# A change to a kernel

A Trainium2 kernel in raw Bass. Each change is traced through the code before it is run; then its result is given, and at the end why.

## The inputs

From the reference program:

~~~python
kernel_name = 'mk_seq_preln_d1_jaxref_r8_c0f5d7'
_drawn_inputs = setup_inputs
def setup_inputs(seed: int=0):
    np.random.seed(seed)
    _w = jnp.asarray
    def _L0_attn_setup():
        import jax, jax.numpy as jnp
        import numpy as np
        EPS = 1e-08
        def log_g(x):
            return jnp.where(x >= 0, jnp.log(jax.nn.relu(x) + 0.5 + EPS), -jax.nn.softplus(-x) + EPS)
        key = jax.random.key(seed)
        k_x, k_w = jax.random.split(key)
        B, S, D, H = (8, 512, 128, 128)
        x_t = jax.random.normal(k_x, (B, S, D), dtype=jnp.float32)
        std = np.sqrt(2.0 / (5.0 * (3 * H)))
        W = jax.random.normal(k_w, (3 * H, D), dtype=jnp.float32) * std
        return {'x_t': x_t, 'W': W}
    _L0_attn_in = _L0_attn_setup()
    def _L0_ffn_setup():
        import jax, jax.numpy as jnp
        import numpy as np
        B, S, D, E, F = (2, 256, 128, 8, 512)
        key = jax.random.key(seed)
        k1, k2, k3, k4 = jax.random.split(key, 4)
        x = jax.random.normal(k1, (B, S, D), dtype=jnp.float32)
        gate_w = jax.random.normal(k2, (E, D), dtype=jnp.float32) * 0.02
        w1 = jax.random.normal(k3, (E, D, F), dtype=jnp.float32) * 0.02
        w2 = jax.random.normal(k4, (E, F, D), dtype=jnp.float32) * 0.02
        return {'x': x, 'gate_w': gate_w, 'w1': w1, 'w2': w2}
    _L0_ffn_in = _L0_ffn_setup()
    _d = {'L0_attn_x_t': _L0_attn_in['x_t'], 'L0_attn_W': _L0_attn_in['W'], 'L0_ffn_gate_w': _L0_ffn_in['gate_w'], 'L0_ffn_w1': _L0_ffn_in['w1'], 'L0_ffn_w2': _L0_ffn_in['w2']}
    _x0 = _d['L0_attn_x_t']
    _d['L0_attn_x_t'] = jax.random.normal(jax.random.fold_in(jax.random.key(seed), 1), (16, 256, 128), dtype=_x0.dtype)
    del _x0
    return _d
def setup_inputs(seed=0):
    import zlib
    import numpy as np
    out = dict(_drawn_inputs(seed))
    spreads = {}
    factors = {}
    for name, (base, spread) in spreads.items():
        noise = np.random.default_rng([zlib.crc32(name.encode()), seed]).standard_normal(out[name].shape)
        drawn = base * np.exp(spread * noise) if base else spread * noise
        out[name] = jnp.asarray(drawn.astype(out[name].dtype))
    for name, factor in factors.items():
        out[name] = (out[name] * factor).astype(out[name].dtype)
    return out
~~~

## The kernel

This version passes the check below.

~~~python
import concourse.bass as bass
from concourse import mybir
from contextlib import ExitStack
def build_gru_and_routed_ffn(nc, x_in, W_in, gate_w_in, w1_in, w2_in, out):
    f32, bf16, i32 = mybir.dt.float32, mybir.dt.bfloat16, mybir.dt.int32
    ALU, ACT, AX = mybir.AluOpType, mybir.ActivationFunctionType, mybir.AxisListType
    P = 128
    B, S, D = x_in.shape
    H = W_in.shape[0] // 3
    E, _, F = w1_in.shape
    T = B * S
    NT = T // P
    BT = 4
    N = BT * P
    NB = NT // BT
    FC = F // P
    NS = NT + E - 1
    GROUP = 3
    NG = NS // GROUP
    RING = 6
    REGION = T + P
    NO_TOKEN = 2 * T
    LN_EPS, EPS = 1e-5, 1e-8
    x_tiles = x_in.rearrange("b s d -> (b s) d").rearrange("(n p) d -> p n d", p=P)
    out_rows = out.rearrange("b s d -> (b s) d")
    rows = nc.dram_tensor("rows_by_expert", (E * REGION, D + 1), f32, kind="Internal").ap()
    ctx = ExitStack()
    with ctx:
        def sb(name, shape, dt=f32):
            return ctx.enter_context(nc.sbuf_tensor(name, shape, dt))
        def sem(name):
            return ctx.enter_context(nc.semaphore(name))
        ident = sb("ident", [P, P])
        ones = sb("ones", [P, P], bf16)
        before = sb("before", [P, P], bf16)
        neg_half = sb("neg_half", [P, BT])
        ln_eps = sb("ln_eps", [P, BT])
        eps = sb("eps", [P, 1])
        scan_ones = sb("scan_ones", [P, E])
        prefer_first = sb("prefer_first", [P, E])
        region_at = sb("region_at", [P, E])
        slot_no = sb("slot_no", [1, NS])
        filler = sb("filler", [P, D + 1])
        W_nat = sb("W_nat", [P, 3, D])
        WT = sb("WT", [P, 3, H])
        gw_nat = sb("gw_nat", [E, D])
        gw_sum = sb("gw_sum", [E, 1])
        gw_mean = sb("gw_mean", [E, 1])
        gw_cen = sb("gw_cen", [E, D])
        gwT = sb("gwT", [P, E])
        w1 = sb("w1", [P, E * F])
        w1h = sb("w1h", [P, E * F], bf16)
        w1l = sb("w1l", [P, E * F], bf16)
        w2 = sb("w2", [P, E * FC * D])
        x = sb("x", [P, NT, D])
        row = sb("row", [P, NT, D + 1])
        st = sb("st", [P, 2, BT, 6])
        mv = sb("mv", [P, 2, BT, 2])
        ve = sb("ve", [P, 2, BT])
        rstd = sb("rstd", [P, NB, BT])
        xn = sb("xn", [P, 2, BT, D])
        xnT = sb("xnT", [P, 2, N])
        L = sb("L", [P, 2, 3, N])
        G = sb("G", [P, 2, N])
        ls = sb("ls", [P, 2, 3, N])
        nd = sb("nd", [P, 2, N])
        sp = sb("sp", [P, 2, N])
        FS = sb("FS", [P, 2, 2, N])
        val = sb("val", [P, 2, N])
        h = sb("h", [P, 2, N])
        lg_x = sb("lg_x", [P, NB, BT, E])
        lg_h = sb("lg_h", [P, BT, E])
        lg = sb("lg", [P, BT, E])
        best = sb("best", [P, BT])
        tied = sb("tied", [P, BT, E])
        pref = sb("pref", [P, BT, E])
        bestp = sb("bestp", [P, BT])
        O = sb("O", [P, 2, BT, E], bf16)
        Osum = sb("Osum", [P, E])
        run = sb("run", [P, NB + 1, E], bf16)
        placed = sb("placed", [P, BT, E])
        sel = sb("sel", [P, BT, E])
        place = sb("place", [P, 2, BT], i32)
        n_f = sb("n_f", [1, E])
        n_up = sb("n_up", [1, E], i32)
        nt_i = sb("nt_i", [1, E], i32)
        nt = sb("nt", [1, E])
        cs = sb("cs", [1, E])
        fill_f = sb("fill_f", [1, E])
        fill_at = sb("fill_at", [1, E], i32)
        past = sb("past", [1, NS, E])
        past_nt = sb("past_nt", [1, NS, E])
        e_of = sb("e_of", [1, NS])
        base = sb("base", [1, NS])
        in_e = sb("in_e", [1, NS])
        e_row = sb("e_row", [1, NS])
        at_f = sb("at_f", [1, NS])
        slot_at = sb("slot_at", [1, NS], i32)
        slot_w = sb("slot_w", [1, NS], i32)
        xg = [sb(f"xg{n}", [P, D + 1]) for n in range(NS)]
        st2 = sb("st2", [P, NS, 6])
        mv2 = sb("mv2", [P, NS, 2])
        ve2 = sb("ve2", [P, NS])
        rstd2 = sb("rstd2", [P, NS])
        xn2 = sb("xn2", [P, 3, D])
        xh = sb("xh", [P, 3, P], bf16)
        xl = sb("xl", [P, 3, P], bf16)
        hid = sb("hid", [P, 3, F])
        yo = [sb(f"yo{k}", [P, D]) for k in range(RING)]
        T1 = ctx.enter_context(nc.psum_tensor("T1", [P, 512], f32))
        T2 = ctx.enter_context(nc.psum_tensor("T2", [P, 512], f32))
        gates = [ctx.enter_context(nc.psum_tensor(f"gates{k}", [P, 3, N], f32)) for k in range(2)]
        PU = [gates[0][:, k, :] for k in range(3)]
        PY = [gates[1][:, k, 0:D] for k in range(3)]
        PX = [T1[:, 0:P], T2[:, 0:P]]
        names = """ident_zero ident_done before_one before_done pool_consts dve_consts W_loaded gw_loaded w1_loaded
        w2_loaded gw_steps gw_centred WT_ready WT_sb stats ve_done rstd_done norm xT_ready xT_sb gates_done absd expd
        lnd ls_done nd_done ad_done spe_done sp_done logF_done F_done g_done v_done scan_done hb_ready x2_done
        lg_x_ready lg_x_done lg_ready route onehot placed_done run_done rank_ready place_done w1h_done w1l_done
        n_ready table fillers_ready slots_ready fillers_stored stats2 aggr2 ve2_done rstd2_done norm2 xg_turned
        xh_done xl_done up_done gelu_done down_done y_done""".split()
        s = {n: sem(n) for n in names}
        x_loaded = [sem(f"x_loaded{b}") for b in range(NB)]
        rows_scattered = [sem(f"rows_scattered{q}") for q in range(2)]
        rows_loaded = [sem(f"rows_loaded{g}") for g in range(NG)]
        scattered = [sem(f"scattered{k}") for k in range(RING)]
        def wait(eng, name, value):
            if type(value) is not int or value > 0:
                eng.wait_ge(s[name] if type(name) is str else name, value)
        def is_block(b):
            return 0 <= b < NB
        STEPS = range(-3, NB + 2)
        FFN_STEPS = range(-6, NS + 4)
        def is_slot(n):
            return 0 <= n < NS
        block = ctx.enter_context(nc.Block())
        @block.sync
        def _(sp):
            sp.dma_start(x[:, 0:BT, :], x_tiles[:, 0:BT, :]).then_inc(x_loaded[0], 16)
            sp.dma_start(W_nat[:], W_in.rearrange("(g p) d -> p g d", p=P)).then_inc(s["W_loaded"], 16)
            sp.dma_start(gw_nat[:], gate_w_in).then_inc(s["gw_loaded"], 16)
            for b in range(1, NB):
                sp.dma_start(x[:, b * BT:(b + 1) * BT, :], x_tiles[:, b * BT:(b + 1) * BT, :]).then_inc(x_loaded[b], 16)
            sp.dma_start(w1[:].rearrange("p (e f) -> p e f", e=E), w1_in.rearrange("e d f -> d e f")).then_inc(s["w1_loaded"], 16)
            sp.dma_start(w2[:].rearrange("p (e c d) -> p e c d", e=E, c=FC),
                         w2_in.rearrange("e (c p) d -> p e c d", p=P)).then_inc(s["w2_loaded"], 16)
            sp.wait_ge(s["fillers_ready"], 1)
            for e in range(E):
                at = sp.value_load(fill_at[0:1, e:e + 1], min_val=e * REGION, max_val=e * REGION + T)
                sp.dma_start(rows[bass.ds(at, P), :], filler[:]).then_inc(s["fillers_stored"], 16)
            sp.wait_ge(s["slots_ready"], 1)
            sp.wait_ge(s["fillers_stored"], 16 * E)
            for q in range(2):
                sp.wait_ge(rows_scattered[q], 16 * NT // 2)
            for n in range(NS):
                at = sp.value_load(slot_at[0:1, n:n + 1], min_val=0, max_val=E * REGION - P)
                sp.dma_start(xg[n][:], rows[bass.ds(at, P), :]).then_inc(rows_loaded[n // GROUP], 16)
        @block.gpsimd
        def _(pool):
            pool.memset(ident[:], 0.0).then_inc(s["ident_zero"], 1)
            pool.memset(before[:], 1.0).then_inc(s["before_one"], 1)
            pool.memset(neg_half[:], -0.5)
            pool.memset(ln_eps[:], LN_EPS)
            pool.memset(filler[:], 0.0)
            pool.wait_ge(s["ident_zero"], 1)
            pool.affine_select(out=ident[:], in_=ident[:], compare_op=ALU.not_equal, fill=1.0, base=0,
                               pattern=[[-1, P]], channel_multiplier=1).then_inc(s["ident_done"], 1)
            pool.iota(prefer_first[:], [[-1, E]], base=E, channel_multiplier=0, allow_small_or_imprecise_dtypes=True)
            pool.iota(region_at[:], [[REGION, E]], base=0, channel_multiplier=0, allow_small_or_imprecise_dtypes=True)
            pool.iota(slot_no[:], [[1, NS]], base=0, channel_multiplier=0, allow_small_or_imprecise_dtypes=True)
            pool.iota(row[:, :, D:D + 1].rearrange("p t a -> p (t a)").bitcast(i32), [[P, NT]], base=0, channel_multiplier=1)
            pool.wait_ge(s["before_one"], 1)
            pool.affine_select(out=before[:], in_=before[:], compare_op=ALU.is_gt, fill=0.0, base=0,
                               pattern=[[1, P]], channel_multiplier=-1).then_inc(s["pool_consts"], 1)
            pool.wait_ge(s["pool_consts"], 1)
            pool.iota(filler[:, D:D + 1].bitcast(i32), [[0, 1]], base=NO_TOKEN, channel_multiplier=0).then_inc(s["pool_consts"], 1)
            last_row = pool.to_reg(E * REGION - 1)
            last_token = pool.to_reg(T - 1)
            def scatter_rows(b, t0, t1):
                for t in range(t0, t1):
                    pool.indirect_dma_start(rows, bass.IndirectOffsetOnAxis(place[:, b % 2, t:t + 1], 0), row[:, b * BT + t, :],
                                            None, bounds_check=last_row, oob_is_err=False).then_inc(rows_scattered[b % 2], 16)
            for i in STEPS:
                if is_block(b := i - 1):
                    wait(pool, "F_done", b + 1)
                    pool.tensor_tensor(G[:, b % 2], G[:, b % 2], FS[:, b % 2, 1], ALU.add).then_inc(s["g_done"], 1)
                if is_block(b := i):
                    wait(pool, "ls_done", b + 1)
                    wait(pool, "logF_done", b - 1)
                    pool.tensor_tensor(nd[:, b % 2], ls[:, b % 2, 0], ls[:, b % 2, 1], ALU.subtract).then_inc(s["nd_done"], 1)
                if is_block(b := i - 2):
                    wait(pool, "place_done", b + 1)
                    scatter_rows(b, 0, 1)
                if is_block(b := i + 3):
                    q = b % 2
                    wait(pool, "stats", 2 * b + 2)
                    pool.tensor_tensor(ve[:, q], mv[:, q, :, 1], ln_eps[:], ALU.add).then_inc(s["ve_done"], 1)
                    wait(pool, "ve_done", b + 1)
                    pool.tensor_tensor(rstd[:, b], ve[:, q], neg_half[:], ALU.pow).then_inc(s["rstd_done"], 1)
                if is_block(b := i - 2):
                    scatter_rows(b, 1, BT)
            for n in FFN_STEPS:
                if is_slot(n - 4):
                    r = (n - 4) % RING
                    pool.wait_ge(s["y_done"], n - 3)
                    pool.indirect_dma_start(out_rows, bass.IndirectOffsetOnAxis(xg[n - 4][:, D:D + 1].bitcast(i32), 0), yo[r][:],
                                            None, bounds_check=last_token, oob_is_err=False).then_inc(scattered[r], 16)
                if (n + 6) % GROUP == 0 and is_slot(n + 6):
                    g = (n + 6) // GROUP
                    c = slice(g * GROUP, (g + 1) * GROUP)
                    wait(pool, "aggr2", g + 1)
                    pool.tensor_tensor(ve2[:, c], mv2[:, c, 1], ln_eps[:, 0:GROUP], ALU.add).then_inc(s["ve2_done"], 1)
                    wait(pool, "ve2_done", g + 1)
                    pool.tensor_tensor(rstd2[:, c], ve2[:, c], neg_half[:, 0:GROUP], ALU.pow).then_inc(s["rstd2_done"], 1)
            for r in range(RING):
                pool.wait_ge(scattered[r], 16 * ((NS - 1 - r) // RING + 1))
        @block.scalar
        def _(act):
            act.preload_act_table_set("natural_log_exp_and_others")
            act.wait_ge(s["WT_ready"], 1)
            act.activation(WT[:].rearrange("p g h -> p (g h)"), T1[:, 0:3 * H], ACT.Copy)
            act.activation(gwT[:], T1[:, 3 * H:3 * H + E], ACT.Copy).then_inc(s["WT_sb"], 1)
            act.wait_ge(s["dve_consts"], 1)
            for i in STEPS:
                if is_block(b := i + 2):
                    wait(act, "xT_ready", b + 1)
                    wait(act, "gates_done", b - 1)
                    act.activation(xnT[:, b % 2], T2[:], ACT.Copy).then_inc(s["xT_sb"], 1)
                if is_block(b := i + 1):
                    q = b % 2
                    wait(act, "gates_done", b + 1)
                    wait(act, "ls_done", b - 1)
                    act.activation(L[:, q, 2], gates[q][:, 2, :], ACT.Relu, scale=-1.0)
                    act.activation(L[:, q, 0:2], gates[q][:, 0:2, :], ACT.Abs).then_inc(s["absd"], 1)
                    wait(act, "v_done", b - 1)
                    act.activation(G[:, q], gates[q][:, 2, :], ACT.Relu)
                    wait(act, "absd", b + 1)
                    act.activation(L[:, q], L[:, q], ACT.Exp, scale=-1.0).then_inc(s["expd"], 1)
                if is_block(b := i):
                    q = b % 2
                    wait(act, "ad_done", b + 1)
                    act.activation(sp[:, q], sp[:, q], ACT.Exp, scale=-1.0).then_inc(s["spe_done"], 1)
                    wait(act, "spe_done", b + 1)
                    act.activation(sp[:, q], sp[:, q], ACT.Ln, bias=1.0).then_inc(s["sp_done"], 1)
                if is_block(b := i + 1):
                    q = b % 2
                    wait(act, "expd", b + 1)
                    act.activation(L[:, q], L[:, q], ACT.Ln, bias=1.0).then_inc(s["lnd"], 1)
                if is_block(b := i):
                    q = b % 2
                    wait(act, "logF_done", b + 1)
                    wait(act, "scan_done", b - 1)
                    act.activation(FS[:, q], ls[:, q, 1:3], ACT.Exp, bias=eps[:, 0:1]).then_inc(s["F_done"], 1)
                if i == NB - 1:
                    act.wait_ge(s["w1_loaded"], 16)
                if i >= NB - 1:
                    for c in ([0], [1, 2], [3])[i - NB + 1]:
                        c4 = slice(c * E * F // 4, (c + 1) * E * F // 4)
                        act.activation(w1h[:, c4], w1[:, c4], ACT.Copy).then_inc(s["w1h_done"], 1)
            act.preload_act_table_set("gelu_and_others")
            for n in FFN_STEPS:
                if is_slot(n):
                    wait(act, "up_done", n + 1)
                    wait(act, "down_done", n - 2)
                    act.activation(hid[:, n % 3], PU[n % 3], ACT.Gelu).then_inc(s["gelu_done"], 1)
                if is_slot(m := n + 2):
                    wait(act, "xg_turned", m + 1)
                    wait(act, "up_done", m - 2)
                    act.activation(xh[:, m % 3], PX[m % 2], ACT.Copy).then_inc(s["xh_done"], 1)
        @block.vector
        def _(dve):
            dve.memset(ones[:], 1.0)
            dve.memset(eps[:], EPS)
            dve.memset(scan_ones[:], 1.0)
            dve.memset(run[:, 0], 0.0).then_inc(s["dve_consts"], 1)
            dve.wait_ge(s["gw_loaded"], 16)
            dve.tensor_reduce(gw_sum[:], gw_nat[:], AX.X, ALU.add).then_inc(s["gw_steps"], 1)
            dve.wait_ge(s["gw_steps"], 1)
            dve.tensor_scalar(gw_mean[:], gw_sum[:], 1.0 / D, None, ALU.mult).then_inc(s["gw_steps"], 1)
            dve.wait_ge(s["gw_steps"], 2)
            dve.tensor_scalar(gw_cen[:], gw_nat[:], gw_mean[:, 0:1], None, ALU.subtract).then_inc(s["gw_centred"], 1)
            routed = [0]
            def after(ins):
                routed[0] += 1
                ins.then_inc(s["route"], 1)
                dve.wait_ge(s["route"], routed[0])
            def tiles_of(ap):
                return ap.unsqueeze(1).to_broadcast([P, BT, E])
            def experts_of(ap):
                return ap.unsqueeze(2).to_broadcast([P, BT, E])
            def link(ins):
                routed[0] += 1
                ins.then_inc(s["route"], 1)
            def linked():
                dve.wait_ge(s["route"], routed[0])
            for i in STEPS:
                a, routing = i - 1, is_block(i - 1)
                if is_block(b := i):
                    q = b % 2
                    wait(dve, "lnd", b + 1)
                    dve.scalar_tensor_tensor(ls[:, q].rearrange("p g n -> p (g n)"),
                                             gates[q][:].rearrange("p g n -> p (g n)"), 0.0,
                                             L[:, q].rearrange("p g n -> p (g n)"), ALU.min, ALU.subtract).then_inc(s["ls_done"], 1)
                if is_block(b := i - 1):
                    q = b % 2
                    wait(dve, "g_done", b + 1)
                    dve.scalar_tensor_tensor(val[:, q], FS[:, q, 0], 1.0, G[:, q], ALU.subtract, ALU.mult).then_inc(s["v_done"], 1)
                if is_block(b := i + 2):
                    wait(dve, "lg_x_ready", b + 1)
                    dve.tensor_copy(lg_x[:, b], T2[:, 0:BT * E].rearrange("p (t e) -> p t e", t=BT)).then_inc(s["lg_x_done"], 1)
                if is_block(b := i - 1):
                    q = b % 2
                    wait(dve, "v_done", b + 1)
                    for n in range(N // S):
                        c = slice(n * S, (n + 1) * S)
                        ins = dve.tensor_tensor_scan(h[:, q, c], FS[:, q, 0, c], val[:, q, c], 0.0, ALU.mult, ALU.subtract)
                    ins.then_inc(s["scan_done"], 1)
                if is_block(b := i + 3):
                    wait(dve, x_loaded[b], 16)
                    for t in range(BT):
                        ins = dve.bn_stats(st[:, b % 2, t], x[:, b * BT + t])
                    ins.then_inc(s["stats"], 1)
                if is_block(b := i):
                    wait(dve, "nd_done", b + 1)
                    dve.tensor_scalar(sp[:, b % 2].bitcast(i32), nd[:, b % 2].bitcast(i32), 0x7FFFFFFF, None, ALU.bitwise_and).then_inc(s["ad_done"], 1)
                if is_block(b := i + 3):
                    wait(dve, "stats", 2 * b + 1)
                    for t in range(BT):
                        ins = dve.bn_aggr(mv[:, b % 2, t], st[:, b % 2, t])
                    ins.then_inc(s["stats"], 1)
                if is_block(b := i - 1):
                    c = slice(b * BT, (b + 1) * BT)
                    wait(dve, "hb_ready", b + 1)
                    dve.tensor_tensor(row[:, c, 0:D], x[:, c, :], T1[:].rearrange("p (t d) -> p t d", t=BT), ALU.add).then_inc(s["x2_done"], 1)
                if routing:
                    wait(dve, "lg_ready", a + 1)
                    link(dve.tensor_tensor(lg_h[:], T2[:, BT * E:2 * BT * E].rearrange("p (t e) -> p t e", t=BT),
                                           experts_of(rstd[:, a]), ALU.mult))
                    linked()
                    link(dve.tensor_tensor(lg[:], lg_x[:, a], lg_h[:], ALU.add))
                if is_block(b := i):
                    q = b % 2
                    wait(dve, "sp_done", b + 1)
                    dve.scalar_tensor_tensor(ls[:, q, 1], nd[:, q], 0.0, sp[:, q], ALU.min, ALU.subtract).then_inc(s["logF_done"], 1)
                if routing:
                    linked()
                    link(dve.tensor_reduce(best[:], lg[:], AX.X, ALU.max))
                if is_block(b := i + 3):
                    wait(dve, "rstd_done", b + 1)
                    wait(dve, "xT_ready", b - 1)
                for t in range(BT):
                    if is_block(b := i + 3):
                        ins = dve.tensor_scalar(xn[:, b % 2, t], x[:, b * BT + t], mv[:, b % 2, t, 0:1], rstd[:, b, t:t + 1],
                                                ALU.subtract, ALU.mult)
                        if t == BT - 1:
                            ins.then_inc(s["norm"], 1)
                    if routing and t == 0:
                        linked()
                        link(dve.tensor_tensor(tied[:], lg[:], experts_of(best[:]), ALU.is_equal))
                    if routing and t == 1:
                        linked()
                        link(dve.tensor_tensor(pref[:], tied[:], tiles_of(prefer_first[:]), ALU.mult))
                    if routing and t == 2:
                        linked()
                        link(dve.tensor_reduce(bestp[:], pref[:], AX.X, ALU.max))
                if routing:
                    linked()
                    dve.tensor_tensor(O[:, a % 2], pref[:], experts_of(bestp[:]), ALU.is_equal).then_inc(s["onehot"], 1)
                    wait(dve, "onehot", a + 1)
                    link(dve.tensor_reduce(Osum[:], O[:, a % 2].rearrange("p t e -> p e t"), AX.X, ALU.add))
                    linked()
                    dve.tensor_tensor(run[:, a + 1], run[:, a], Osum[:], ALU.add).then_inc(s["run_done"], 1)
                    wait(dve, "rank_ready", a + 1)
                    dve.tensor_tensor(placed[:], T2[:, 64:64 + BT * E].rearrange("p (t e) -> p t e", t=BT),
                                      tiles_of(region_at[:]), ALU.add).then_inc(s["placed_done"], 1)
                    wait(dve, "placed_done", a + 1)
                    link(dve.tensor_tensor(sel[:], placed[:], O[:, a % 2], ALU.mult))
                    linked()
                    wait(dve, rows_scattered[a % 2], 16 * BT * (a // 2))
                    with nc.allow_low_precision("whole numbers below 2**24"):
                        dve.tensor_reduce(place[:, a % 2], sel[:], AX.X, ALU.add).then_inc(s["place_done"], 1)
            def per_slot(ap):
                return ap.unsqueeze(1).to_broadcast([1, NS, E])
            dve.wait_ge(s["n_ready"], 1)
            after(dve.tensor_copy(n_f[:], T2[0:1, 0:E]))
            dve.tensor_scalar(n_up[:], n_f[:], float(P - 1), None, ALU.add)
            after(dve.tensor_tensor(fill_f[:], n_f[:], region_at[0:1, :], ALU.add))
            dve.tensor_copy(fill_at[:], fill_f[:]).then_inc(s["fillers_ready"], 1)
            after(dve.tensor_scalar(nt_i[:], n_up[:], 7, None, ALU.arith_shift_right))
            after(dve.tensor_copy(nt[:], nt_i[:]))
            after(dve.tensor_tensor_scan(cs[:], scan_ones[0:1, :], nt[:], 0.0, ALU.mult, ALU.add))
            after(dve.tensor_tensor(past[:], per_slot(cs[:]), slot_no[:].unsqueeze(2).to_broadcast([1, NS, E]), ALU.is_le))
            dve.tensor_reduce(e_of[:], past[:], AX.X, ALU.add)
            after(dve.tensor_tensor(past_nt[:], past[:], per_slot(nt[:]), ALU.mult))
            dve.tensor_scalar(e_row[:], e_of[:], float(REGION), None, ALU.mult)
            after(dve.tensor_reduce(base[:], past_nt[:], AX.X, ALU.add))
            dve.tensor_scalar(slot_w[:], e_of[:], float(E - 1), float(F), ALU.min, ALU.mult)
            after(dve.tensor_tensor(in_e[:], slot_no[:], base[:], ALU.subtract))
            after(dve.scalar_tensor_tensor(at_f[:], in_e[:], float(P), e_row[:], ALU.mult, ALU.add))
            dve.tensor_scalar(slot_at[:], at_f[:], fill_f[0:1, E - 1:E], None, ALU.min).then_inc(s["slots_ready"], 1)
            for c in range(4):
                c4 = slice(c * E * F // 4, (c + 1) * E * F // 4)
                dve.wait_ge(s["w1h_done"], c + 1)
                dve.tensor_tensor(w1l[:, c4], w1[:, c4], w1h[:, c4], ALU.subtract).then_inc(s["w1l_done"], 1)
            for n in FFN_STEPS:
                if is_slot(m := n - 3):
                    wait(dve, "down_done", m + 1)
                    if m >= RING:
                        dve.wait_ge(scattered[m % RING], 16 * (m // RING))
                    dve.tensor_tensor(yo[m % RING][:], PY[m % 3], xg[m][:, 0:D], ALU.add).then_inc(s["y_done"], 1)
                if is_slot(m := n + 3):
                    wait(dve, "rstd2_done", m // GROUP + 1)
                    wait(dve, "xg_turned", m - 2)
                    dve.tensor_scalar(xn2[:, m % 3], xg[m][:, 0:D], mv2[:, m, 0:1], rstd2[:, m:m + 1], ALU.subtract, ALU.mult).then_inc(s["norm2"], 1)
                group = (n + 6) % GROUP == 0 and is_slot(n + 6)
                if group:
                    g = (n + 6) // GROUP
                    dve.wait_ge(rows_loaded[g], 16 * GROUP)
                    for m in range(n + 6, n + 6 + GROUP):
                        ins = dve.bn_stats(st2[:, m], xg[m][:, 0:D])
                    ins.then_inc(s["stats2"], 1)
                if is_slot(m := n + 2):
                    wait(dve, "xh_done", m + 1)
                    wait(dve, "up_done", m - 2)
                    dve.tensor_tensor(xl[:, m % 3], PX[m % 2], xh[:, m % 3], ALU.subtract).then_inc(s["xl_done"], 1)
                if group:
                    dve.wait_ge(s["stats2"], g + 1)
                    for m in range(n + 6, n + 6 + GROUP):
                        ins = dve.bn_aggr(mv2[:, m], st2[:, m])
                    ins.then_inc(s["aggr2"], 1)
        @block.tensor
        def _(pe):
            pe.wait_ge(s["ident_done"], 1)
            pe.wait_ge(s["W_loaded"], 16)
            for g in range(3):
                pe.transpose(T1[:, g * H:(g + 1) * H], W_nat[:, g, :], ident[:])
            pe.wait_ge(s["gw_centred"], 1)
            pe.transpose(T1[:, 3 * H:3 * H + E], gw_cen[:], ident[0:E, 0:E]).then_inc(s["WT_ready"], 1)
            for i in STEPS:
                if is_block(b := i + 2):
                    if b == 0:
                        pe.wait_ge(s["WT_sb"], 1)
                    wait(pe, "xT_sb", b + 1)
                    for t in range(BT):
                        ins = pe.matmul(T2[:, t * E:(t + 1) * E], xnT[:, b % 2, t * P:(t + 1) * P], gwT[:], start=True, stop=True)
                    ins.then_inc(s["lg_x_ready"], 1)
                    wait(pe, "ls_done", b - 1)
                    for g in range(1):
                        pe.matmul(gates[b % 2][:, g, :], WT[:, g, :], xnT[:, b % 2], start=True, stop=True)
                if is_block(b := i - 1):
                    wait(pe, "scan_done", b + 1)
                    wait(pe, "x2_done", b)
                    for t in range(BT):
                        ins = pe.transpose(T1[:, t * D:(t + 1) * D], h[:, b % 2, t * P:(t + 1) * P], ident[:])
                    ins.then_inc(s["hb_ready"], 1)
                    wait(pe, "lg_x_done", min(b + 4, NB))
                    for t in range(BT):
                        ins = pe.matmul(T2[:, (BT + t) * E:(BT + t + 1) * E], h[:, b % 2, t * P:(t + 1) * P], gwT[:], start=True, stop=True)
                    ins.then_inc(s["lg_ready"], 1)
                if is_block(b := i + 2):
                    for g in range(1, 3):
                        ins = pe.matmul(gates[b % 2][:, g, :], WT[:, g, :], xnT[:, b % 2], start=True, stop=True)
                    ins.then_inc(s["gates_done"], 1)
                if is_block(b := i - 1):
                    q = b % 2
                    if b == 0:
                        pe.wait_ge(s["pool_consts"], 1)
                        pe.wait_ge(s["dve_consts"], 1)
                    ranks = T2[:, 64:64 + BT * E]
                    wait(pe, "onehot", b + 1)
                    wait(pe, "run_done", b)
                    pe.matmul(ranks, before[:], O[:, q].rearrange("p t e -> p (t e)"), start=True, stop=False)
                    pe.matmul(ranks, ones[:], run[:, b].unsqueeze(1).to_broadcast([P, BT, E]), start=False, stop=False)
                    for t in range(BT - 1):
                        ins = pe.matmul(T2[:, 64 + (t + 1) * E:64 + BT * E], ones[:],
                                        O[:, q, t].unsqueeze(1).to_broadcast([P, BT - 1 - t, E]),
                                        start=False, stop=(t == BT - 2))
                    ins.then_inc(s["rank_ready"], 1)
                if is_block(b := i + 3):
                    wait(pe, "norm", b + 1)
                    wait(pe, "xT_sb", b)
                    wait(pe, "lg_x_done", b)
                    wait(pe, "placed_done", b - 3)
                    for t in range(BT):
                        ins = pe.transpose(T2[:, t * P:(t + 1) * P], xn[:, b % 2, t], ident[:])
                    ins.then_inc(s["xT_ready"], 1)
            pe.wait_ge(s["run_done"], NB)
            pe.wait_ge(s["placed_done"], NB)
            pe.matmul(T2[:, 0:E], ones[:], run[:, NB], start=True, stop=True).then_inc(s["n_ready"], 1)
            pe.wait_ge(s["place_done"], NB)
            pe.wait_ge(s["slots_ready"], 1)
            pe.wait_ge(s["w2_loaded"], 16)
            pe.wait_ge(s["w1l_done"], 4)
            first_channel = [None] * NS
            for n in FFN_STEPS:
                if is_slot(n):
                    w = first_channel[n]
                    wait(pe, "xl_done", n + 1)
                    for c in range(FC):
                        o = PU[n % 3][:, c * P:(c + 1) * P]
                        hi, lo = w1h[:, bass.ds(w + c * P, P)], w1l[:, bass.ds(w + c * P, P)]
                        pe.matmul(o, hi, xh[:, n % 3], start=True, stop=False)
                        pe.matmul(o, hi, xl[:, n % 3], start=False, stop=False)
                        ins = pe.matmul(o, lo, xh[:, n % 3], start=False, stop=True)
                    ins.then_inc(s["up_done"], 1)
                if is_slot(m := n + 2):
                    wait(pe, "norm2", m + 1)
                    pe.transpose(PX[m % 2], xn2[:, m % 3], ident[:]).then_inc(s["xg_turned"], 1)
                if is_slot(m := n - 2):
                    w = first_channel[m]
                    wait(pe, "gelu_done", m + 1)
                    if not is_slot(n):
                        wait(pe, "y_done", m - 2)
                    for c in range(FC):
                        ins = pe.matmul(PY[m % 3], hid[:, m % 3, c * P:(c + 1) * P], w2[:, bass.ds(w + c * D, D)],
                                        start=(c == 0), stop=(c == FC - 1))
                    ins.then_inc(s["down_done"], 1)
                if is_slot(m := n + 1) and m % GROUP == 0:
                    _, found = nc.values_load_multi_w_load_instructions(
                        slot_w[0:1, m:m + GROUP], engines=[mybir.EngineType.PE], min_val=0, max_val=(E - 1) * F,
                        skip_runtime_bounds_check_because="VectorE clamps the expert to 0 .. E - 1")
                    first_channel[m:m + GROUP] = found
_INS = ["L0_attn_x_t", "L0_attn_W", "L0_ffn_gate_w", "L0_ffn_w1", "L0_ffn_w2"]
def kernel(**inputs):
    import numpy as _np
    import concourse.bacc as _bacc
    from concourse import mybir as _mybir
    from concourse.bass_utils import run_bass_kernel_spmd as _run
    nc = _bacc.Bacc("TRN2", target_bir_lowering=False, num_devices=1)
    arrays, args = {}, []
    for name in _INS:
        a = _np.ascontiguousarray(inputs[name])
        arrays[f"in_{name}_dram"] = a
        args.append(nc.dram_tensor(f"in_{name}_dram", a.shape, _mybir.dt.from_np(a.dtype), kind="ExternalInput").ap())
    args.append(nc.dram_tensor("out_0_dram", inputs["L0_attn_x_t"].shape, _mybir.dt.float32, kind="ExternalOutput").ap())
    build_gru_and_routed_ffn(nc, *args)
    r = _run(nc, [arrays], core_ids=[0])
    return r.results[0]["out_0_dram"]
~~~

## The check

Each version is built for the chip and then run in the instruction-level simulator with its race detector on. The run must end, and the outputs must be finite and agree with the reference within bounds. A version can fail by a data race, a semaphore race, a deadlock, NaN or inf, wrong values, a read of memory that it has not written, or a refusal by the build. The simulator fills memory that was never written with NaN and refuses most reads of bytes that still belong to an earlier tile.

## Change 1, to the kernel above

~~~diff
--- before.py
+++ after.py
@@ -222,15 +222,17 @@
             act.activation(gwT[:], T1[:, 3 * H:3 * H + E], ACT.Copy).then_inc(s["WT_sb"], 1)
             act.wait_ge(s["dve_consts"], 1)
             for i in STEPS:
-                if is_block(b := i + 2):
-                    wait(act, "xT_ready", b + 1)
-                    wait(act, "gates_done", b - 1)
-                    act.activation(xnT[:, b % 2], T2[:], ACT.Copy).then_inc(s["xT_sb"], 1)
                 if is_block(b := i + 1):
                     q = b % 2
                     wait(act, "gates_done", b + 1)
                     wait(act, "ls_done", b - 1)
                     act.activation(L[:, q, 2], gates[q][:, 2, :], ACT.Relu, scale=-1.0)
+                if is_block(b := i + 2):
+                    wait(act, "xT_ready", b + 1)
+                    wait(act, "lg_x_ready", b - 1)
+                    act.activation(xnT[:, b % 2], T2[:], ACT.Copy).then_inc(s["xT_sb"], 1)
+                if is_block(b := i + 1):
+                    q = b % 2
                     act.activation(L[:, q, 0:2], gates[q][:, 0:2, :], ACT.Abs).then_inc(s["absd"], 1)
                     wait(act, "v_done", b - 1)
                     act.activation(G[:, q], gates[q][:, 2, :], ACT.Relu)
@@ -305,9 +307,9 @@
                     q = b % 2
                     wait(dve, "g_done", b + 1)
                     dve.scalar_tensor_tensor(val[:, q], FS[:, q, 0], 1.0, G[:, q], ALU.subtract, ALU.mult).then_inc(s["v_done"], 1)
-                if is_block(b := i + 2):
+                if is_block(b := i + 1):
                     wait(dve, "lg_x_ready", b + 1)
-                    dve.tensor_copy(lg_x[:, b], T2[:, 0:BT * E].rearrange("p (t e) -> p t e", t=BT)).then_inc(s["lg_x_done"], 1)
+                    dve.tensor_copy(lg_x[:, b], T1[:, 0:BT * E].rearrange("p (t e) -> p t e", t=BT)).then_inc(s["lg_x_done"], 1)
                 if is_block(b := i - 1):
                     q = b % 2
                     wait(dve, "v_done", b + 1)
@@ -441,26 +443,27 @@
                     if b == 0:
                         pe.wait_ge(s["WT_sb"], 1)
                     wait(pe, "xT_sb", b + 1)
-                    for t in range(BT):
-                        ins = pe.matmul(T2[:, t * E:(t + 1) * E], xnT[:, b % 2, t * P:(t + 1) * P], gwT[:], start=True, stop=True)
-                    ins.then_inc(s["lg_x_ready"], 1)
                     wait(pe, "ls_done", b - 1)
-                    for g in range(1):
+                    for g in range(2):
                         pe.matmul(gates[b % 2][:, g, :], WT[:, g, :], xnT[:, b % 2], start=True, stop=True)
                 if is_block(b := i - 1):
                     wait(pe, "scan_done", b + 1)
-                    wait(pe, "x2_done", b)
+                    wait(pe, "lg_x_done", min(b + 3, NB))
                     for t in range(BT):
                         ins = pe.transpose(T1[:, t * D:(t + 1) * D], h[:, b % 2, t * P:(t + 1) * P], ident[:])
                     ins.then_inc(s["hb_ready"], 1)
-                    wait(pe, "lg_x_done", min(b + 4, NB))
+                    wait(pe, "xT_sb", min(b + 4, NB))
                     for t in range(BT):
                         ins = pe.matmul(T2[:, (BT + t) * E:(BT + t + 1) * E], h[:, b % 2, t * P:(t + 1) * P], gwT[:], start=True, stop=True)
                     ins.then_inc(s["lg_ready"], 1)
                 if is_block(b := i + 2):
-                    for g in range(1, 3):
+                    for g in range(2, 3):
                         ins = pe.matmul(gates[b % 2][:, g, :], WT[:, g, :], xnT[:, b % 2], start=True, stop=True)
                     ins.then_inc(s["gates_done"], 1)
+                    wait(pe, "x2_done", b - 2)
+                    for t in range(BT):
+                        ins = pe.matmul(T1[:, t * E:(t + 1) * E], xnT[:, b % 2, t * P:(t + 1) * P], gwT[:], start=True, stop=True)
+                    ins.then_inc(s["lg_x_ready"], 1)
                 if is_block(b := i - 1):
                     q = b % 2
                     if b == 0:
@@ -479,7 +482,6 @@
                 if is_block(b := i + 3):
                     wait(pe, "norm", b + 1)
                     wait(pe, "xT_sb", b)
-                    wait(pe, "lg_x_done", b)
                     wait(pe, "placed_done", b - 3)
                     for t in range(BT):
                         ins = pe.transpose(T2[:, t * P:(t + 1) * P], xn[:, b % 2, t], ident[:])
~~~

### Trace

1. The hunks in order.
- ScalarE: the `xnT` copy for b=i+2 moves behind the first `ACT.Relu` of b=i+1. Its guard changes from `gates_done` b-1 to `lg_x_ready` b-1. It touches T2 and xnT.
- VectorE: the `lg_x` copy moves from block i+2 to block i+1 and reads `T1[:, 0:BT * E]` instead of T2.
- TensorE, head of the step: the lg_x matmuls leave, and two gate matmuls are issued there instead of one.
- TensorE, block i-1: `wait(pe, "x2_done", b)` becomes `wait(pe, "lg_x_done", min(b + 3, NB))`, and `lg_x_done` min(b+4, NB) becomes `xT_sb` min(b+4, NB).
- TensorE, second i+2 part: only gate 2 remains; then comes `x2_done` b-2, then lg_x matmuls into T1[:, 0:32].
- TensorE, i+3 part: `wait(pe, "lg_x_done", b)` is removed.

2. Sizes: T = 16·256 = 4096, so NT = 32, NB = 8, BT·E = 32, and STEPS runs from -3 to 9. Each step on TensorE now has parts A (b=i+2, gates 0 and 1), B (b=i-1, transposes of h into T1, then T2[32:64]), C (b=i+2, gate 2, then lg_x into T1[0:32]), D (ranks in T2[64:96]) and E (b=i+3, transposes into T2).

3. Can the `xnT` copy overwrite an operand still in use? Block b replaces block b-2, which the gate and lg_x matmuls read. `wait(act, "lg_x_ready", b - 1)` counts blocks 0..b-2, and lg_x is the last reader of the block on TensorE. For b=2 it asks for 1, for b=7 for 6. The Trainium skill's TensorE page states that MATMULs start and complete in program order, so the gates are finished too. This is closed.

4. Does the new order on ScalarE deadlock? At step i=3 it asks for `gates_done` 5 (block 4, part C of TensorE step 2), then `xT_ready` 6 (part E of step 2), then `lg_x_ready` 4. TensorE step 2 asks for `xT_sb` 5, made by ScalarE step 2, and for `lg_x_done` 4 in part B (block 1), made by VectorE step 2 from lg_x block 3, which TensorE step 1 issues. Part C of step 2 asks for `x2_done` 2, made by VectorE step 2 after `hb_ready` 2, and part B of step 2 gives that. VectorE reaches x2 through `nd_done` and `stats`, neither of which waits on part C of that step. No cycle shows.

5. Is T2 still safe in part E without `lg_x_done`? lg_x no longer lives there. Remaining T2 readers are the `xnT` copy, covered by `xT_sb` b, and the `lg_h` and `placed` reads of block b-4, covered by `placed_done` b-3, since `lg_h` precedes `placed` on VectorE. At step 5 and later part E does not run. At step 6, part B writes T2[32:64] for block 5 after `scan_done` 6, which VectorE issues after waiting on `placed_done` 5. The part B wait on `xT_sb` min(b+4, NB) orders the last copy out of T2. This holds.

6. Does dropping `x2_done` b in part B expose T1? In steps 1 to 5, part C waits on `x2_done` i, covering block i-1 before lg_x is written. For step 7 (block 6) there was no part C in step 6. Its `scan_done` 7 comes from a VectorE scan queued behind the x2 add of block 5, and the engine's queue is strict FIFO per the Trainium skill's PSUM page. Between them VectorE also waits on `route` counts of ops later than that add. The order stands, and step 8 is alike.

7. Is the T1[0:32] slot read before the next lg_x overwrites it? In steps 1 to 5, part B waits on `lg_x_done` i+2, i.e. blocks 0..i+1, before part C writes block i+2. Step 1 asks for 3, blocks 0, 1, 2. That is sound. But part B exists only for `is_block(i - 1)`, so steps -2, -1 and 0 have no such wait.

8. Step -2: TensorE passes `WT_sb`, `xT_sb` 1, writes gates of block 0 and lg_x block 0 into T1[0:32], and raises `lg_x_ready` to 1. The reader is in VectorE step -1: `dve.tensor_copy(lg_x[:, b], T1[:, 0:BT * E]...)` with b = 0, after `lg_x_ready` 1, raising `lg_x_done` to 1.

9. TensorE continues: part E of step -2 asks for `norm` 2 and `xT_sb` 1, with `placed_done` -2 and so no wait. `norm` 2 comes from VectorE step -2, where `is_block(i + 1)` is false, so that precedes the copy of block 0. Part A of step -1 asks for `xT_sb` 2 and `ls_done` 0, which emits nothing. Part B is absent. Part C emits no wait for `x2_done` -1. Then lg_x block 1 goes to T1[0:32].

10. Does an indirect path order the copy of block 0 before that write? `xT_sb` 2 is produced by ScalarE step -1, which waits on `gates_done` 1, `xT_ready` 2 and nothing positive from `ls_done` or `lg_x_ready`. `xT_ready` 2 rests on `norm` 2, hence on `stats` and `rstd_done` of block 1, all from VectorE step -2 and GpSimd step -2. None comes from VectorE step -1. The copy of block 0 and the matmuls of block 1 touch the same 32 columns of one bank with nothing between them. The Trainium skill's PSUM page says a TensorE write and a VectorE read in one bank and quadrant collide without any arbitration.

11. Step 0 is alike. lg_x block 2 is written after `xT_sb` 3 and `ls_done` 1. `ls_done` 1 is raised by VectorE step 0 before its copy of block 1, and `norm` 3 belongs to VectorE step -1. So the copy of block 1 is unordered with it as well. The removed `wait(pe, "lg_x_done", b)` in part E used to cover these trips: at step -2 it asked for 1 and at step -1 for 2.

12. Weighing: no deadlock is found, and T2 and xnT stay ordered. The missing order on T1[0:32] in steps -1 and 0 is in the program whatever the timing. If the write won, lg_x of block 0 would also hold block 1's logits, but the unordered pair is met first. The forecast is a data race on PSUM bank T1 between TensorE's lg_x matmuls and VectorE's `lg_x` copy.

Verdict before the run: it fails with a data race (chance of passing: 6 in 100).

### Result

The version failed with a data race.

~~~text
PsumBankConflict: PSUM bank conflict (core 0): PE WRITE(T1) and the earlier DVE READ(T1) both use PSUM bank 0, partitions 0-31, and nothing orders them: the earlier instruction is DVE instruction #32 and engine PE is only synchronized with DVE instructions through #31.
Prior Instruction I-1432 : DVE TensorCopy wait:S[lg_x_ready]>=1 out=[dt.float32@lg_x_set:[[256, 128], [1, 32]]] in=[dt.float32@T1_set:[[512, 128], [1, 32]]]  update:S[lg_x_done]++1
Current Instruction I-2356 :  PE Matmult out=[dt.float32@T1_set:[[512, 128], [1, 8]]] in=[dt.float32@gwT_set:[[8, 128], [1, 8]], dt.float32@xnT_set+512:[[1024, 128], [1, 128]]] start_tensor_calc=True stop_tensor_calc=True tile_size=(128, 128) tile_position=(0, 0) 
~~~

## Trying a fix

Step 10 found this fault. DVE instruction #32, waiting on `lg_x_ready` >= 1, is the block 0 copy; the PE Matmult reading `xnT_set+512` is block 1's first, and PE knows DVE only through #31. Part C needs `lg_x_done` b, which also mends step 11's case.

~~~diff
--- before.py
+++ after.py
@@ -462,4 +462,5 @@
                     ins.then_inc(s["gates_done"], 1)
                     wait(pe, "x2_done", b - 2)
+                    wait(pe, "lg_x_done", b)
                     for t in range(BT):
                         ins = pe.matmul(T1[:, t * E:(t + 1) * E], xnT[:, b % 2, t * P:(t + 1) * P], gwT[:], start=True, stop=True)
~~~

Every lg_x write for block b now follows the copy of block b-1. At steps -1 and 0 this asks for counts 1 and 2; their copies need `lg_x_ready` 1 and 2, raised one TensorE step earlier, and block 0's `lnd` rests on gates already issued. From step 1 the count repeats part B's wait. The new risk is a deadlock, which that order excludes; a hidden T1 race in the tail is the smaller remaining doubt. Chance of passing: 90 in 100.

The patched version passed the check.

The run confirms the cure in the simulator (the patched version was not run on a chip): `wait(pe, "lg_x_done", b)` closes both prologue pairs, although neither was tested alone. From step 1 to step 5 it repeats part B's count and adds no order. It gives up, at steps -1 and 0, the freedom to issue the matmuls before VectorE's copy. The same wait before part C's gate 2 matmul would also do, but would hold that matmul back too.

## Why change 1 failed

The deciding rule is from the Trainium skill's PSUM page: a TensorE write and a VectorE read in one bank and quadrant need a semaphore; the hardware neither arbitrates nor stalls. Before the change, `wait(pe, "lg_x_done", b)` in part E ordered these trips. A chip is therefore exposed to `PSUM_COLLISION` or wrong logits. Transposes, a ScalarE copy and gate matmuls lie between, so timing may often hide it; not run.

The trace in hindsight. The forecast was right. Steps 9 and 10 decided it, and they hold: at i=-1 part B is absent and `x2_done` asks for nothing. The message settles only the pair of step 10. It does not settle the second pair, in step 11; the patched version does not have it, since block 2 there waits on `lg_x_done` 2. The first run stopped at the first conflict and so left the doubts closed in steps 3 to 6 open; the patched version keeps those lines and ran to the end without a race or a deadlock. No step rested on left-out lines.

To carry over. When a PSUM result moves to another bank, or its reader moves to another step, check in every trip that some remaining wait still orders each read before the next write. The prologue trips, where guarded blocks such as `is_block(i - 1)` are skipped, are the ones to miss.
